# GpSimd side of the expert pipeline: index copies staged a step ahead of the gathers, and the accumulating scatters moved further behind

A Trainium2 kernel in raw Bass, reviewed for correctness before it was run.

## The reference

~~~python
import numpy as np
import jax
import jax.numpy as jnp
def _softmax(x, axis=-1):
    return jax.nn.softmax(x, axis=axis)
def _gelu(x):
    return jax.nn.gelu(x, approximate=True)
def _silu(x):
    return jax.nn.silu(x)
def _sigmoid(x):
    return jax.nn.sigmoid(x)
def _layernorm(x, axis=-1, eps=1e-05):
    m = jnp.mean(x, axis=axis, keepdims=True)
    v = jnp.var(x, axis=axis, keepdims=True)
    return (x - m) / jnp.sqrt(v + eps)
def _scatter_add(tgt, idx, src, axis=0):
    return tgt.at[idx].add(src)
def _segment_sum(src, seg, n):
    return jax.ops.segment_sum(src, seg, n)
kernel_name = 'mk_adaln_d2_jaxref_r8_d861df'
def setup_inputs(seed: int=0):
    np.random.seed(seed)
    _w = jnp.asarray
    def _L0_attn_setup():
        import jax, jax.numpy as jnp
        import numpy as np
        H = 16
        key = jax.random.key(seed)
        k1, k2, k3, k4, k5 = jax.random.split(key, 5)
        B, S, D = (2, 256, 256)
        scale = 1.0 / np.sqrt(D)
        x = jax.random.normal(k1, (B, S, D), dtype=jnp.float32)
        Wq = jax.random.normal(k2, (D, D), dtype=jnp.float32) * scale
        Wk = jax.random.normal(k3, (D, D), dtype=jnp.float32) * scale
        Wv = jax.random.normal(k4, (D, D), dtype=jnp.float32) * scale
        Wo = jax.random.normal(k5, (D, D), dtype=jnp.float32) * scale
        return {'x': x, 'Wq': Wq, 'Wk': Wk, 'Wv': Wv, 'Wo': Wo}
    _L0_attn_in = _L0_attn_setup()
    def _L0_ffn_setup():
        import jax, jax.numpy as jnp
        import numpy as np
        E, TOP_K, D, H = (8, 2, 256, 176)
        B, S = (2, 256)
        key = jax.random.key(seed)
        ks = jax.random.split(key, 8)
        x = jax.random.normal(ks[0], (B, S, D), dtype=jnp.float32)
        gate_w = jax.random.normal(ks[1], (E, D), dtype=jnp.float32) * (1.0 / np.sqrt(D))
        gate_b = jax.random.normal(ks[2], (E,), dtype=jnp.float32) * 0.01
        bias = jnp.zeros((E,), dtype=jnp.float32)
        w1 = jax.random.normal(ks[3], (E, H, D), dtype=jnp.float32) * (1.0 / np.sqrt(D))
        b1 = jax.random.normal(ks[4], (E, H), dtype=jnp.float32) * 0.01
        w2 = jax.random.normal(ks[5], (E, D, H), dtype=jnp.float32) * (1.0 / np.sqrt(H))
        b2 = jax.random.normal(ks[6], (E, D), dtype=jnp.float32) * 0.01
        return {'x': x, 'gate_w': gate_w, 'gate_b': gate_b, 'bias': bias, 'w1': w1, 'b1': b1, 'w2': w2, 'b2': b2}
    _L0_ffn_in = _L0_ffn_setup()
    _L0_c = _w((lambda *s: np.random.randn(*s).astype(np.float32) * 0.05)(2, 256))
    _L0_wmod = _w((lambda *s: np.random.randn(*s).astype(np.float32) * 0.05)(256, 6 * 256) * 256 ** (-0.5))
    def _L1_attn_setup():
        import jax, jax.numpy as jnp
        import numpy as np
        HIDDEN = 256
        HEADS = 16
        HEAD_SIZE = HIDDEN // HEADS
        key = jax.random.key(seed)
        ks = jax.random.split(key, 9)
        s = 1.0 / np.sqrt(HIDDEN)
        inp = {'x': jax.random.normal(ks[0], (2, 256, HIDDEN), dtype=jnp.float32)}
        for i, name in enumerate(['q', 'k', 'v', 'o']):
            inp[f'w{name}'] = jax.random.uniform(ks[1 + 2 * i], (HIDDEN, HIDDEN), jnp.float32, -s, s)
            inp[f'b{name}'] = jax.random.uniform(ks[2 + 2 * i], (HIDDEN,), jnp.float32, -s, s)
        return inp
    _L1_attn_in = _L1_attn_setup()
    def _L1_ffn_setup():
        import jax, jax.numpy as jnp
        import numpy as np
        ALPHA = 1.702
        LIMIT = 7.0
        EPS = 1e-05
        TOP_K = 4
        key = jax.random.key(seed)
        ks = jax.random.split(key, 8)
        B, S, H, I, E = (2, 64, 256, 256, 16)
        return {'x': jax.random.normal(ks[0], (B, S, H), jnp.float32), 'norm_w': jnp.ones((H,), jnp.float32), 'gate_w': jax.random.normal(ks[1], (E, H), jnp.float32) * 0.02, 'gate_b': jax.random.normal(ks[2], (E,), jnp.float32) * 0.02, 'w1': jax.random.normal(ks[3], (E, 2 * I, H), jnp.float32) * 0.02, 'b1': jax.random.normal(ks[4], (E, 2 * I), jnp.float32) * 0.02, 'w2': jax.random.normal(ks[5], (E, H, I), jnp.float32) * 0.02, 'b2': jax.random.normal(ks[6], (E, H), jnp.float32) * 0.02}
    _L1_ffn_in = _L1_ffn_setup()
    _L1_c = _w((lambda *s: np.random.randn(*s).astype(np.float32) * 0.05)(2, 256))
    _L1_wmod = _w((lambda *s: np.random.randn(*s).astype(np.float32) * 0.05)(256, 6 * 256) * 256 ** (-0.5))
    _d = {'L0_attn_x': _L0_attn_in['x'], 'L0_attn_Wq': _L0_attn_in['Wq'], 'L0_attn_Wk': _L0_attn_in['Wk'], 'L0_attn_Wv': _L0_attn_in['Wv'], 'L0_attn_Wo': _L0_attn_in['Wo'], 'L0_ffn_gate_w': _L0_ffn_in['gate_w'], 'L0_ffn_gate_b': _L0_ffn_in['gate_b'], 'L0_ffn_bias': _L0_ffn_in['bias'], 'L0_ffn_w1': _L0_ffn_in['w1'], 'L0_ffn_b1': _L0_ffn_in['b1'], 'L0_ffn_w2': _L0_ffn_in['w2'], 'L0_ffn_b2': _L0_ffn_in['b2'], 'L0_c': _L0_c, 'L0_wmod': _L0_wmod, 'L1_attn_wq': _L1_attn_in['wq'], 'L1_attn_bq': _L1_attn_in['bq'], 'L1_attn_wk': _L1_attn_in['wk'], 'L1_attn_bk': _L1_attn_in['bk'], 'L1_attn_wv': _L1_attn_in['wv'], 'L1_attn_bv': _L1_attn_in['bv'], 'L1_attn_wo': _L1_attn_in['wo'], 'L1_attn_bo': _L1_attn_in['bo'], 'L1_ffn_norm_w': _L1_ffn_in['norm_w'], 'L1_ffn_gate_w': _L1_ffn_in['gate_w'], 'L1_ffn_gate_b': _L1_ffn_in['gate_b'], 'L1_ffn_w1': _L1_ffn_in['w1'], 'L1_ffn_b1': _L1_ffn_in['b1'], 'L1_ffn_w2': _L1_ffn_in['w2'], 'L1_ffn_b2': _L1_ffn_in['b2'], 'L1_c': _L1_c, 'L1_wmod': _L1_wmod}
    _x0 = _d['L0_attn_x']
    _d['L0_attn_x'] = jax.random.normal(jax.random.fold_in(jax.random.key(seed), 1), (2, 512, 256), dtype=_x0.dtype)
    del _x0
    return _d
def reference(L0_attn_x, L0_attn_Wq, L0_attn_Wk, L0_attn_Wv, L0_attn_Wo, L0_ffn_gate_w, L0_ffn_gate_b, L0_ffn_bias, L0_ffn_w1, L0_ffn_b1, L0_ffn_w2, L0_ffn_b2, L0_c, L0_wmod, L1_attn_wq, L1_attn_bq, L1_attn_wk, L1_attn_bk, L1_attn_wv, L1_attn_bv, L1_attn_wo, L1_attn_bo, L1_ffn_norm_w, L1_ffn_gate_w, L1_ffn_gate_b, L1_ffn_w1, L1_ffn_b1, L1_ffn_w2, L1_ffn_b2, L1_c, L1_wmod):
    def _L0_attn_ref(x, Wq, Wk, Wv, Wo):
        import jax, jax.numpy as jnp
        import numpy as np
        H = 16
        B, S, D = x.shape
        hd = D // H
        def split_heads(t):
            return t.reshape(B, S, H, hd).transpose(0, 2, 1, 3)
        q = split_heads(x @ Wq.T)
        k = split_heads(x @ Wk.T)
        v = split_heads(x @ Wv.T)
        scores = jnp.einsum('bhqd,bhkd->bhqk', q, k) / jnp.sqrt(jnp.asarray(hd, x.dtype))
        causal = jnp.tril(jnp.ones((S, S), dtype=bool))
        scores = jnp.where(causal, scores, -jnp.inf)
        attn = jax.nn.softmax(scores, axis=-1)
        out = jnp.einsum('bhqk,bhkd->bhqd', attn, v)
        out = out.transpose(0, 2, 1, 3).reshape(B, S, D)
        return out @ Wo.T
    def _L0_ffn_ref(x, gate_w, gate_b, bias, w1, b1, w2, b2):
        import jax, jax.numpy as jnp
        import numpy as np
        E, TOP_K, D, H = (8, 2, 256, 176)
        B, S = (2, 256)
        b, s, d = x.shape
        xf = x.reshape(-1, d)
        scores = xf @ gate_w.T + gate_b + bias
        top_scores, top_idx = jax.lax.top_k(scores, TOP_K)
        gates = jax.nn.softmax(top_scores, axis=-1)
        comb = jnp.sum(jax.nn.one_hot(top_idx, E, dtype=gates.dtype) * gates[..., None], axis=1)
        h = jax.nn.silu(jnp.einsum('td,ehd->teh', xf, w1) + b1)
        y = jnp.einsum('teh,edh->ted', h, w2) + b2
        out = jnp.einsum('ted,te->td', y, comb)
        return out.reshape(b, s, d)
    def _L1_attn_ref(x, wq, bq, wk, bk, wv, bv, wo, bo):
        import jax, jax.numpy as jnp
        import numpy as np
        HIDDEN = 256
        HEADS = 16
        HEAD_SIZE = HIDDEN // HEADS
        B, S, H = x.shape
        nh, hd = (HEADS, HEAD_SIZE)
        def proj(w, b):
            y = jnp.einsum('bsh,dh->bsd', x, w) + b
            return y.reshape(B, S, nh, hd).transpose(0, 2, 1, 3)
        q = proj(wq, bq)
        k = proj(wk, bk)
        v = proj(wv, bv)
        scores = jnp.einsum('bhqd,bhkd->bhqk', q, k) / jnp.sqrt(jnp.float32(hd))
        causal = jnp.tril(jnp.ones((S, S), dtype=bool))
        scores = jnp.where(causal, scores, -jnp.inf)
        attn = jax.nn.softmax(scores, axis=-1)
        ctx = jnp.einsum('bhqk,bhkd->bhqd', attn, v)
        ctx = ctx.transpose(0, 2, 1, 3).reshape(B, S, H)
        return jnp.einsum('bsh,dh->bsd', ctx, wo) + bo
    def _L1_ffn_ref(x, norm_w, gate_w, gate_b, w1, b1, w2, b2):
        import jax, jax.numpy as jnp
        import numpy as np
        ALPHA = 1.702
        LIMIT = 7.0
        EPS = 1e-05
        TOP_K = 4
        B, S, H = x.shape
        M = B * S
        E = gate_w.shape[0]
        xf = x.reshape(M, H)
        t = xf * jax.lax.rsqrt(jnp.mean(xf * xf, axis=-1, keepdims=True) + EPS) * norm_w
        logits = t @ gate_w.T + gate_b
        vals, idx = jax.lax.top_k(logits, TOP_K)
        gates_k = jax.nn.softmax(vals, axis=-1)
        G = jnp.zeros((M, E), x.dtype).at[jnp.arange(M)[:, None], idx].set(gates_k)
        h = jnp.einsum('mh,eoh->emo', t, w1) + b1[:, None, :]
        a = jnp.minimum(h[..., ::2], LIMIT)
        b = jnp.clip(h[..., 1::2], -LIMIT, LIMIT)
        act = a * jax.nn.sigmoid(ALPHA * a) * (b + 1.0)
        y = jnp.einsum('emi,edi->emd', act, w2) + b2[:, None, :]
        delta = jnp.einsum('me,emd->md', G, y)
        return x + delta.reshape(B, S, H)
    x = L0_attn_x
    mod = (_silu(L0_c) @ L0_wmod).reshape(L0_c.shape[0], 6, 1, -1)
    sa, ca, ga, sb, cb, gb = (mod[:, 0], mod[:, 1], mod[:, 2], mod[:, 3], mod[:, 4], mod[:, 5])
    ga = (2 * (ga >= 0) - 1) * jnp.maximum(jnp.abs(ga), 0.25)
    gb = (2 * (gb >= 0) - 1) * jnp.maximum(jnp.abs(gb), 0.25)
    h = _layernorm(x, axis=-1) * (1 + ca) + sa
    x = x + ga * _L0_attn_ref(h, L0_attn_Wq, L0_attn_Wk, L0_attn_Wv, L0_attn_Wo)
    h = _layernorm(x, axis=-1) * (1 + cb) + sb
    x = x + gb * _L0_ffn_ref(h, L0_ffn_gate_w, L0_ffn_gate_b, L0_ffn_bias, L0_ffn_w1, L0_ffn_b1, L0_ffn_w2, L0_ffn_b2)
    mod = (_silu(L1_c) @ L1_wmod).reshape(L1_c.shape[0], 6, 1, -1)
    sa, ca, ga, sb, cb, gb = (mod[:, 0], mod[:, 1], mod[:, 2], mod[:, 3], mod[:, 4], mod[:, 5])
    ga = (2 * (ga >= 0) - 1) * jnp.maximum(jnp.abs(ga), 0.25)
    gb = (2 * (gb >= 0) - 1) * jnp.maximum(jnp.abs(gb), 0.25)
    h = _layernorm(x, axis=-1) * (1 + ca) + sa
    x = x + ga * _L1_attn_ref(h, L1_attn_wq, L1_attn_bq, L1_attn_wk, L1_attn_bk, L1_attn_wv, L1_attn_bv, L1_attn_wo, L1_attn_bo)
    h = _layernorm(x, axis=-1) * (1 + cb) + sb
    x = x + gb * _L1_ffn_ref(h, L1_ffn_norm_w, L1_ffn_gate_w, L1_ffn_gate_b, L1_ffn_w1, L1_ffn_b1, L1_ffn_w2, L1_ffn_b2)
    return x
_drawn_inputs = setup_inputs
def setup_inputs(seed=0):
    import zlib
    import numpy as np
    out = dict(_drawn_inputs(seed))
    spreads = {'L0_ffn_bias': (0.0, 0.1), 'L1_ffn_norm_w': (1.0, 0.6)}
    factors = {'L0_ffn_gate_b': 7.588,
     'L0_ffn_b1': 8.0,
     'L0_ffn_b2': 8.0,
     'L1_attn_wq': 8.0,
     'L1_attn_bq': 8.0,
     'L1_attn_wk': 8.0,
     'L1_attn_bk': 64.0,
     'L1_attn_wv': 5.143,
     'L1_attn_bv': 8.0,
     'L1_attn_wo': 4.575,
     'L1_attn_bo': 6.428,
     'L1_ffn_gate_w': 8.0,
     'L1_ffn_gate_b': 8.0,
     'L1_ffn_w1': 7.596,
     'L1_ffn_b1': 8.0,
     'L1_ffn_w2': 7.396,
     'L1_ffn_b2': 62.05}
    for name, (base, spread) in spreads.items():
        noise = np.random.default_rng([zlib.crc32(name.encode()), seed]).standard_normal(out[name].shape)
        drawn = base * np.exp(spread * noise) if base else spread * noise
        out[name] = jnp.asarray(drawn.astype(out[name].dtype))
    for name, factor in factors.items():
        out[name] = (out[name] * factor).astype(out[name].dtype)
    return out
~~~

## The kernel before

This version passed the check below.

Parts that the change does not touch are left out, as marked.

~~~python
from contextlib import ExitStack
import concourse.bass as bass
from concourse import mybir
P = 128
D = 256
KD = D // P
B = 2
S = 512
T = B * S
NT = T // P
TB = S // P
H = 16
HD = D // H
HG = 4
NG = B * H // HG
TERMS = 6
QSIDE = [0, 0, 1, 0, 2, 1]
KSIDE = [0, 1, 0, 2, 0, 1]
SROWS = TERMS * HD
MROWS = SROWS + 2
EPS = 1e-5
LN_CLAMP = 0.25
PK = [0, 512, 1024, 896]
PTW = 1280
BIG_NEG = -1e30
F32 = mybir.dt.float32
BF16 = mybir.dt.bfloat16
I32 = mybir.dt.int32
U32 = mybir.dt.uint32
ALU = mybir.AluOpType
ACT = mybir.ActivationFunctionType
AX = mybir.AxisListType
EXPERTS = [8, 16]
TOPK = [2, 4]
HB = [192, 512]
HK = [96, 128]
HALF = 256
ALPHA = 1.702
LIMIT = 7.0
SLOTS_T = [(T * k - e) // P + e for e, k in zip(EXPERTS, TOPK)]
WROW = [2 * HB[l] + 2 * D for l in range(2)]
BROW = [HB[l] + D for l in range(2)]
UNROLL = 4
STEADY = 7
TILES_BEFORE = [[16 * sum(len(range(r, n, 4)) for n in SLOTS_T[:l]) for r in range(4)] for l in range(3)]
TILES_TO = [0, SLOTS_T[0]]
CONST_W = P + 16 + 8 + 256 + 48 + P + NT + 1
MT = 48
BIG_W = 16 * WROW[1]
def build_kernel(nc, dram, out):
    with ExitStack() as ctx:
        def sb(name, shape, dt=F32):
            return ctx.enter_context(nc.sbuf_tensor(name, shape, dt))
        def sem(name):
            return ctx.enter_context(nc.semaphore(name))
        def sems(name, n=2):
            return [sem(f"{name}{i}") for i in range(n)]
        x = sb("x", [P, NT, D])
        big = sb("big", [P, BIG_W])
        ptm = sb("ptm", [P, 2 * HG * PTW])
        tok = sb("tok", [P, NT, D])
        feat = sb("feat", [P, KD, T])
        modbc = sb("modbc", [P, B, 4, D])
        parts = sb("parts", [P, 2, 2, 3, S], BF16)
        tok_flat = tok[:, :, :].rearrange("p t c -> p (t c)")
        qkf = tok_flat[:, 0:2 * S].rearrange("p (n t) -> p n t", n=2)
        rest = tok_flat[:, 2 * S:3 * S]
        wqkv = sb("wqkv", [P, KD, 3 * D])
        wo = sb("wo", [P, KD, D])
        ctxden = sb("ctxden", [P, 2, S])
        consts = sb("consts", [P, CONST_W])
        constb_f = ptm[:, 0:3 * P]
        constb = sb("constb", [P, 3, P], BF16)
        cT = sb("cT", [P, 2, KD, B])
        silc = sb("silc", [P, 2, KD, B])
        silb = ptm[:, 4096:4096 + KD * B * P].rearrange("p (k b n) -> p k b n", k=KD, b=B)
        modcol = sb("modcol", [P, 2, 4, B])
        rows = sb("rows", [P, 3, D])
        qkb = sb("qkb", [P, 4])
        qkb4 = sb("qkb4", [P, 4])
        gbias = sb("gbias", [P, 3, 16])
        gw = sb("gw", [P, 2, KD, 16])
        stats = sb("stats", [P, NT, 6])
        mv = sb("mv", [P, NT, 2])
        rstd = sb("rstd", [P, NT])
        vareps = sb("vareps", [P, NT])
        neghalf = sb("neghalf", [P, NT])
        sumsq = sb("sumsq", [P, NT])
        mx = sb("mx", [P, 2, 16])
        mneg = sb("mneg", [P, 2, 32], BF16)
        mT = sb("mT", [32, 2, P], BF16)
        rden = sb("rden", [P, 2, 16])
        tmp = sb("tmp", [P, 2, D])
        parts_flat = parts[:, :, :, :, :].rearrange("p a b c d -> p (a b c d)")
        bfull = parts_flat[0:16, 0:2 * BROW[1]].bitcast(F32)
        bparts = parts_flat[0:16, 2 * BROW[1]:5 * BROW[1]].rearrange("p (r c) -> p r c", r=3)
        logit = sb("logit", [P, NT, 16])
        top8 = sb("top8", [P, NT, 8])
        idx8 = sb("idx8", [P, NT, 8], U32)
        idf = sb("idf", [P, NT, 4])
        feat_flat = feat[:, :, :].rearrange("p k t -> p (k t)")
        onehot = feat_flat[:, 0:NT * 4 * 16]
        picked = feat_flat[:, NT * 4 * 16:NT * 4 * 16 + 48 * 16]
        chosen = sb("chosen", [P, NT * 16], BF16)
        gate = sb("gate", [P, NT, 4])
        gexp = sb("gexp", [P, NT, 4])
        gsum = sb("gsum", [P, NT])
        grec = sb("grec", [P, NT])
        ntile = sb("ntile", [P, 16])
        excl = sb("excl", [P, 16])
        incl = sb("incl", [P, 16])
        slot = sb("slot", [P, NT * 16])
        slotf = sb("slotf", [P, NT * 4])
        place = sb("place", [P, NT * 4])
        first = sb("first", [P, NT * 4])
        slot_i = sb("slot_i", [P, NT * 4], I32)
        token_f = sb("token_f", [P, MT])
        token = sb("token", [P, MT], U32)
        weight = sb("weight", [P, MT])
        token_in = sb("token_in", [P, 4], U32)
        token_out = sb("token_out", [P, 4], U32)
        tef = sb("tef", [1, 48])
# ... lines 123 to 132 left out
        o = 16 * BROW[1] // 2
        xt = ptm[:, o:o + 4 * D].rearrange("p (r c) -> p r c", r=4)
        o += 4 * D
        xtT = ptm[:, o:o + 2 * D].rearrange("p (r k c) -> p r k c", r=2, k=KD)
# ... lines 137 to 164 left out
        bank = [ctx.enter_context(nc.psum_tensor(f"bank{i}", [P, 1024], F32)) for i in range(2)]
        bank += [ctx.enter_context(nc.psum_tensor(f"bank{i}", [P, 512], F32)) for i in range(2, 6)]
        ps = [bank[0][:, 0:512], bank[0][:, 512:1024], bank[1][:, 0:512], bank[1][:, 512:1024]]
        ps += [bank[i][:, :] for i in range(2, 6)]
        xs = [nc.dram_tensor(f"token_rows{l}", [T + P, D], F32, kind="Internal") for l in range(2)]
        acc = [[nc.dram_tensor(f"sums{l}_{a}", [T + P, D], F32, kind="Internal") for a in range(2)] for l in range(2)]
# ... lines 171 to 222 left out
        tile_of = sems("tile_of")
        token_picked = sem("token_picked")
        sum_picked = sem("sum_picked")
        placed_ps = sems("placed_ps")
        acc_loaded = sems("acc_loaded")
        rms_in = sem("rms_in")
        rms_out = sem("rms_out")
        tok_ready = sems("tok_ready")
        xt_loaded = sems("xt_loaded", 4)
        xT_ps = sems("xT_ps")
        xT_sb = sems("xT_sb")
# ... lines 234 to 246 left out
        def moe_w1(l, k, e):
            v = big[:, 0:EXPERTS[l] * WROW[l]].rearrange("p (e c) -> p e c", e=EXPERTS[l])
            return v[:, bass.ds(e, 1), k * HB[l]:(k + 1) * HB[l]].rearrange("p a b -> p (a b)")
        def moe_w2(l, k, e):
            v = big[:, 0:EXPERTS[l] * WROW[l]].rearrange("p (e c) -> p e c", e=EXPERTS[l])
            lo = 2 * HB[l] + k * D
            return v[0:HK[l], bass.ds(e, 1), lo:lo + D].rearrange("p a b -> p (a b)")
        def moe_bias(l, lo, hi, e):
            v = brows[0:3, 0:EXPERTS[l] * BROW[l]].rearrange("p (e c) -> p e c", e=EXPERTS[l])
            return v[:, bass.ds(e, 1), lo:hi].rearrange("p a b -> p (a b)")
        A_CHUNKS = [(0, 0, 4), (1, 0, 4), (2, 0, 2), (2, 2, 2), (3, 0, 2), (3, 2, 2)]
        NA = len(A_CHUNKS)
        B_CHUNKS = []
# ... lines 260 to 262 left out
        NB = len(B_CHUNKS)
        def a_view(c):
# ... lines 265 to 269 left out
            return full.rearrange("p (j w) -> p j w", j=2)[:, :, 0:w]
        def tile_at(ii, off):
            return 4 * ii + off, off % 4, ii + off // 4
        def qkv_fills():
            for b in range(B):
                yield from (("q", b, 0), ("k", b, 0), ("v", b, 0), ("v", b, 1), ("q", b, 1), ("k", b, 1))
        FILLS = list(qkv_fills())
# ... lines 277 to 296 left out
        def _(sp):
# ... lines 298 to 311 left out
            for l in range(2):
                for a in range(2):
                    nc.sync.dma_start(acc[l][a][:, :].rearrange("(t p) c -> p t c", p=P),
                                      zeros[:, :].unsqueeze(1).broadcast_to([P, NT + 1, D])).then_inc(zeroed, 16)
                nc.sync.dma_start(xs[l][T:T + P, :], zeros[:, :]).then_inc(zeroed, 16)
            def send_maxima(l, g):
                sp.wait_ge(mT_ready[l], g + 1)
                hl = (g % 2) * HG
                for r in range(2):
                    nc.sync.dma_start(
                        qr[SROWS + r:SROWS + r + 1, (g // 2) % 2, hl:hl + HG, :],
                        mT[r * 16:(r + 1) * 16, g % 2, :]).then_inc(m_rows[l][g % 2], 16)
            for l in range(2):
                spread_unit(sp, nc.sync, l, 0)
                spread_unit(sp, nc.sync, l, 1)
                if l == 1:
                    nc.sync.dma_start(big[:, 0:half], dram["moe1"][:, 0:half]).then_inc(ld_w_lo[1], 16)
                for g in range(NG):
                    send_maxima(l, g)
                for u in range(4):
                    sp.wait_ge(spread[u], 16 * 2 * TERMS * (l + 1))
                nc.sync.dma_start(bfull[0:EXPERTS[l], 0:BROW[l]], dram[f"bias{l}"]).then_inc(ld_bias[l], 16)
                if l == 1:
                    sp.wait_ge(pv_ps[1], NG)
                    nc.sync.dma_start(big[:, half:BIG_W], dram["moe1"][:, half:BIG_W]).then_inc(ld_w_hi, 16)
                else:
                    sp.wait_ge(qkv_ps[0], len(FILLS))
                    nc.sync.dma_start(wqkv[:, :, :], dram["wqkv"][1]).then_inc(ld_wqkv[1], 16)
                    sp.wait_ge(b_ps[0], NB * NG)
                    nc.sync.dma_start(wmods[1], dram["wmod"][1]).then_inc(ld_mod[1], 16)
                sp.wait_ge(bparts_ready[l], 1)
                sp.wait_ge(pv_ps[l], NG)
                for r in range(3):
                    nc.sync.dma_start(
                        brows[r:r + 1, 0:EXPERTS[l] * BROW[l]].rearrange("p (e c) -> p e c", e=EXPERTS[l]),
                        bparts[0:EXPERTS[l], r, 0:BROW[l]]).then_inc(brows_ready[l], 16)
                for b in range(B):
                    sp.wait_ge(tok_ready[l], b + 1)
                    nc.sync.dma_start(xs[l][b * S:(b + 1) * S, :].rearrange("(t p) c -> p t c", p=P),
                                      tok[:, b * TB:(b + 1) * TB, :]).then_inc(rows_stored[l], 16)
                if l == 0:
                    sp.wait_ge(wo_ps[0], NT // 2)
                    nc.sync.dma_start(wo[:, :, :], dram["wo"][1]).then_inc(ld_wo[1], 16)
                for r in range(4):
                    sp.wait_ge(y_summed[r], TILES_BEFORE[l + 1][r])
                for b in range(B):
                    for a in range(2):
                        nc.sync.dma_start(acc_in[:, a, b * TB:(b + 1) * TB, :],
                                          acc[l][a][b * S:(b + 1) * S, :].rearrange("(t p) c -> p t c", p=P)
                                          ).then_inc(acc_loaded[b], 16)
            for b in range(B):
                sp.wait_ge(x_new[1], b + 1)
                nc.sync.dma_start(out[b * S:(b + 1) * S, :].rearrange("(t p) c -> p t c", p=P),
                                  x[:, b * TB:(b + 1) * TB, :]).then_inc(stored, 16)
            sp.wait_ge(stored, 16 * B)
        @block.gpsimd
        def _(pool):
            nc.gpsimd.memset(zeros[:, :], 0.0).then_inc(set_up, 1)
            nc.gpsimd.memset(neghalf[:, :], -0.5).then_inc(pool_own, 1)
            pool.wait_ge(pool_own, 1)
            def inverse_root(l, which, b):
                pool.wait_ge(var_ready[l][which], b + 1)
                c = slice(b * TB, (b + 1) * TB)
                nc.gpsimd.tensor_tensor(rstd[:, c], vareps[:, c], neghalf[:, c], ALU.pow).then_inc(rstd_ready[l][which], 1)
            for l in range(2):
                inverse_root(l, 0, 0)
                inverse_root(l, 0, 1)
                spread_unit(pool, nc.gpsimd, l, 2)
                spread_unit(pool, nc.gpsimd, l, 3)
                for b in range(B):
                    inverse_root(l, 1, b)
                    if l == 1:
                        c = slice(b * TB, (b + 1) * TB)
                        pool.wait_ge(rms_in, b + 1)
                        nc.gpsimd.tensor_tensor(rstd[:, c], vareps[:, c], neghalf[:, c], ALU.pow).then_inc(rms_out, 1)
                def gather(ii, off):
                    i, r, _ = tile_at(ii, off)
                    if not (isinstance(i, int) and i < 4):
                        pool.wait_ge(xT_ps[l], i - 3)
                    nc.gpsimd.tensor_copy(token_in[:, r:r + 1], token[:, bass.ds(i, 1)]).then_inc(token_picked, 1)
                    pool.wait_ge(token_picked, TILES_TO[l] + i + 1)
                    nc.gpsimd.indirect_dma_start(
                        out=xt[:, r, :], out_offset=None, in_=xs[l][:, :],
                        in_offset=bass.IndirectOffsetOnAxis(ap=token_in[:, r:r + 1], axis=0)).then_inc(xt_loaded[r], 16)
                def add_rows(ii, off):
                    i, r, rnd = tile_at(ii, off)
                    pool.wait_ge(y_sb[l], i + 1)
                    if not (isinstance(i, int) and i < 2):
                        _, r2, rnd2 = tile_at(ii, off - 2)
                        pool.wait_ge(y_summed[r2], TILES_BEFORE[l][r2] + 16 * rnd2 + 16)
                    nc.gpsimd.tensor_copy(token_out[:, r:r + 1], token[:, bass.ds(i, 1)]).then_inc(sum_picked, 1)
                    pool.wait_ge(sum_picked, TILES_TO[l] + i + 1)
                    nc.gpsimd.indirect_dma_start(
                        out=acc[l][off % 2][:, :],
                        out_offset=bass.IndirectOffsetOnAxis(ap=token_out[:, r:r + 1], axis=0),
                        in_=yt[:, r, :], in_offset=None, compute_op=ALU.add).then_inc(y_summed[r], 16)
                def pool_step(ii, off):
                    n = SLOTS_T[l]
                    known = isinstance(ii, int)
                    if not known or off < n:
                        gather(ii, off)
                    if not known or 0 <= off - 4 < n:
                        add_rows(ii, off - 4)
                pool.wait_ge(zeroed, 16 * 6)
                pool.wait_ge(rows_stored[l], 16 * B)
                pool.wait_ge(slots_ready[l], 1)
                for s in range(STEADY):
                    pool_step(0, s)
                with pool.Fori(0, (SLOTS_T[l] - STEADY) // UNROLL) as ii:
                    for q in range(UNROLL):
                        pool_step(ii, STEADY + q)
                for s in range(SLOTS_T[l], SLOTS_T[l] + 4):
                    pool_step(0, s)
        @block.scalar
        def _(act):
            act.wait_ge(ld_const, 48)
            nc.scalar.activation(silc[:, :, :, :].rearrange("p l k b -> p (l k b)"),
                                 cT[:, :, :, :].rearrange("p l k b -> p (l k b)"), ACT.Silu).then_inc(silu_done, 1)
            def move_transposed(l, which):
                for b in range(B):
                    for k in range(KD):
                        n = KD * b + k
                        if which == 0:
                            act.wait_ge(mod_sb[l], 1)
                        act.wait_ge(tr_ps[l][which], n + 1)
                        dst, src = feat[:, k, b * S:(b + 1) * S], ps[4 + n % 2]
                        if which == 0:
                            nc.scalar.activation(dst, src, ACT.Identity, scale=modcol[:, l, 2 + k, b:b + 1],
                                                 bias=modcol[:, l, k, b:b + 1]).then_inc(feat_ready[l][which], 1)
                        else:
                            nc.scalar.activation(dst, src, ACT.Copy).then_inc(feat_ready[l][which], 1)
            for l in range(2):
                move_transposed(l, 0)
                m = 0
                if l == 1:
                    act.wait_ge(qkb_done, 1)
                for n, (kind, b, u) in enumerate(FILLS):
                    if kind == "v" and l == 1:
                        continue
                    act.wait_ge(qkv_ps[l], n + 1)
                    src = ps[n % 4]
                    if kind == "v":
                        t = b * TB + 2 * u
                        nc.scalar.activation(vaug[:, t:t + 2, :, 0:HD],
                                             src.rearrange("p (t h d) -> p t h d", t=2, h=H), ACT.Copy).then_inc(v_ready[l], 1)
                        continue
                    side = 0 if kind == "q" else 1
                    unit = 2 * b + u
                    scale = HD ** -0.5 if side == 0 else 1.0
                    bias = 0.0 if l == 0 else qkb4[:, 2 * side + u:2 * side + u + 1]
                    if m >= 2:
                        act.wait_ge(parts_ready[l], m - 1)
                    if unit >= 2:
                        act.wait_ge(spread[unit - 2], 16 * 2 * TERMS * (l + 1))
                    nc.scalar.activation(qkf[:, side, :], src, ACT.Identity, scale=scale, bias=bias).then_inc(act_own, 1)
                    nc.scalar.activation(parts[:, side, unit % 2, 0, :], src, ACT.Identity, scale=scale,
                                         bias=bias).then_inc(qkf_ready[l], 1)
                    m += 1
                def move_context(g):
                    act.wait_ge(pv_ps[l], g + 1)
                    if g >= 2:
                        act.wait_ge(c_tr[l], g - 1)
                    nc.scalar.activation(ctxden[:, g % 2, :], ps[6], ACT.Copy).then_inc(ctxden_ready[l], 1)
                for s in range(NG + 2):
                    if 0 <= s - 2 < NG:
                        move_context(s - 2)
                    g = s - 1
                    if not 0 <= g < NG:
                        continue
                    for c, pieces in enumerate(B_CHUNKS):
                        n = NB * g + c
                        if c == 0 and g >= 2:
                            act.wait_ge(pv_ps[l], g - 1)
                        act.wait_ge(b_ps[l], n + 1)
                        src = ps[4 + c % 2]
                        j, k, _ = pieces[0]
                        if k == 2:
                            dst = pt[:, g % 2, j:j + 2, PK[2]:PK[2] + 256]
                            src = src.rearrange("p (j q) -> p j q", j=2)
                        else:
                            dst = pt[:, g % 2, j, PK[k]:PK[k] + 512]
                        nc.scalar.activation(dst, src, ACT.Exp).then_inc(b_exp[l], 1)
                move_transposed(l, 1)
                move_transposed(l, 2)
                act.wait_ge(gexp_in[l], 1)
                nc.scalar.activation(gexp[:, :, 0:TOPK[l]], gexp[:, :, 0:TOPK[l]], ACT.Exp).then_inc(gexp_done[l], 1)
                def act_x(ii, off):
                    i, _, _ = tile_at(ii, off)
                    act.wait_ge(xT_ps[l], i + 1)
                    if not (isinstance(i, int) and i < 2):
                        act.wait_ge(h_ps[l], i - 1)
                    nc.scalar.activation(xtT[:, off % 2, :, :].rearrange("p k c -> p (k c)"),
                                         ps[off % 2][:, 0:D], ACT.Copy).then_inc(xT_sb[l], 1)
                def act_hid(ii, off):
                    i, _, _ = tile_at(ii, off)
                    if l == 0:
                        act.wait_ge(h_ps[l], i + 1)
                        if not (isinstance(i, int) and i < 2):
                            act.wait_ge(hT_ps[l], i - 1)
                        nc.scalar.activation(hid[:, off % 2, 0:HB[0]], ps[2 + off % 2][:, 0:HB[0]],
# ... lines 512 to 516 left out
                def act_hT(ii, off):
                    i, _, _ = tile_at(ii, off)
                    act.wait_ge(hT_ps[l], i + 1)
                    if not (isinstance(i, int) and i < 2):
                        act.wait_ge(y_ps[l], i - 1)
                    nc.scalar.activation(hidT[:, off % 2, :, :].rearrange("p k c -> p (k c)"),
                                         ps[4 + off % 2][:, 0:D], ACT.Copy).then_inc(hT_sb[l], 1)
                def act_y(ii, off):
                    i, r, rnd = tile_at(ii, off)
                    act.wait_ge(y_ps[l], i + 1)
                    if not (isinstance(i, int) and i < 4):
                        act.wait_ge(y_summed[r], TILES_BEFORE[l][r] + 16 * rnd)
                    nc.scalar.activation(yt[:, r, :], ps[6 + off % 2][:, 0:D], ACT.Copy,
                                         scale=weight[:, bass.ds(i, 1)]).then_inc(y_sb[l], 1)
                def act_step(ii, off):
                    n = SLOTS_T[l]
                    known = isinstance(ii, int)
                    if l == 1 and (not known or off < n):
                        act_x(ii, off)
                    if not known or 0 <= off - 1 < n:
                        act_hid(ii, off - 1)
                    if l == 1 and (not known or 0 <= off - 2 < n):
                        act_hT(ii, off - 2)
                    if not known or 0 <= off - 3 < n:
                        act_y(ii, off - 3)
                for s in range(STEADY):
                    act_step(0, s)
                with act.Fori(0, (SLOTS_T[l] - STEADY) // UNROLL) as ii:
                    for q in range(UNROLL):
                        act_step(ii, STEADY + q)
                for s in range(SLOTS_T[l], SLOTS_T[l] + 3):
                    act_step(0, s)
        @block.vector
        def _(dve):
# ... lines 551 to 570 left out
            def modulation(l):
                dve.wait_ge(mod_ps[l], 1)
                link(nc.vector.tensor_copy(modcol[:, l, 0:2, :].rearrange("p c b -> p (c b)"), ps[7][:, 0:4]))
                nc.vector.tensor_scalar(modcol[:, l, 2:4, :].rearrange("p c b -> p (c b)"), ps[7][:, 4:8], 1.0,
                                        None, ALU.add).then_inc(mod_sb[l], 1)
                for b in range(B):
                    gb = modbc[:, b, 3, :] if l == 0 else gb_next[:, b, :]
# ... lines 578 to 580 left out
                    settle()
                    link(nc.vector.tensor_scalar(tmp[:, :, :], tmp[:, :, :], 1.0, None, ALU.subtract))
                    for r, (src, dst) in enumerate(gates):
                        count(nc.vector.tensor_tensor(dst, src, tmp[:, r, :], ALU.mult))
# ... lines 585 to 587 left out
                    count(nc.vector.tensor_copy(modbc[:, b, 1, :], ps[2 * b][:, D:2 * D]))
                    count(nc.vector.tensor_scalar(modbc[:, b, 2, :], ps[2 * b + 1][:, 0:D], 1.0, None, ALU.add))
                    settle()
                    dve.sem_inc(mod_sb[l], 1)
            def normalise(l, which, b):
# ... lines 593 to 598 left out
                c = slice(b * TB, (b + 1) * TB)
                nc.vector.tensor_scalar(vareps[:, c], mv[:, c, 1], EPS, None, ALU.add).then_inc(var_ready[l][which], 1)
                dve.wait_ge(rstd_ready[l][which], b + 1)
                for t in range(b * TB, (b + 1) * TB):
# ... lines 603 to 606 left out
            for l in range(2):
                if l == 1:
                    dve.wait_ge(ld_small, 64)
                    link(nc.vector.tensor_scalar(qkb4[:, 0:2], qkb[:, 0:2], HD ** -0.5, None, ALU.mult))
                    nc.vector.tensor_copy(qkb4[:, 2:4], qkb[:, 2:4]).then_inc(qkb_done, 1)
                for b in range(B):
# ... lines 613 to 645 left out
                def split_maxima(g):
                    dve.wait_ge(a_max[l], NA * (g + 1))
                    link(nc.vector.tensor_scalar(mneg[:, g % 2, 0:16], mx[:, g % 2, :], -1.0, None, ALU.mult))
                    nc.vector.scalar_tensor_tensor(mneg[:, g % 2, 16:32], mx[:, g % 2, :], -1.0, mneg[:, g % 2, 0:16],
                                                   ALU.mult, ALU.subtract).then_inc(m_ready[l], 1)
# ... lines 651 to 696 left out
                for b in range(B):
# ... lines 698 to 705 left out
                    if l == 1:
                        t4 = xt
                        link(nc.vector.tensor_tensor(t4, tok[:, rng, :],
                                                     modbc[:, b, 3, :].unsqueeze(1).broadcast_to(wide), ALU.mult))
# ... lines 710 to 722 left out
                E, K = EXPERTS[l], TOPK[l]
# ... lines 724 to 742 left out
                ch = chosen[:, 0:NT * E].rearrange("p (t e) -> p t e", t=NT)
                with nc.allow_low_precision(reason="zeros and ones"):
                    nc.vector.tensor_reduce(ch, oh.rearrange("p t k e -> p t e k"), AX.X, ALU.add).then_inc(chosen_ready[l], 1)
                gk = gexp[:, :, 0:K]
# ... lines 747 to 768 left out
                link(nc.vector.tensor_copy(slot_i[:, 0:NT * K], slotf[:, 0:NT * K]))
                link(nc.vector.tensor_scalar(slot_i[:, 0:NT * K], slot_i[:, 0:NT * K], P - 1, None, ALU.bitwise_and))
                link(nc.vector.tensor_copy(place[:, 0:NT * K], slot_i[:, 0:NT * K]))
                link(nc.vector.tensor_tensor(first[:, 0:NT * K], slotf[:, 0:NT * K], place[:, 0:NT * K], ALU.subtract))
                link(nc.vector.tensor_scalar(first[:, 0:NT * K], first[:, 0:NT * K], 1.0 / P, None, ALU.mult))
                n = SLOTS_T[l]
                dve.wait_ge(brows_ready[l], 48)
                at_p = at_place[:, 0:NT * K * P].rearrange("p (n c) -> p n c", n=NT * K)
                at_t = at_tile[:, 0:NT * K * 2 * MT].rearrange("p (n a c) -> p n a c", n=NT * K, a=2)
                for t in range(NT):
# ... lines 779 to 785 left out
                    settle()
                    link(nc.vector.tensor_scalar(at_t[:, c, 0, :], at_t[:, c, 1, :], left[:, t:t + 1], None, ALU.mult))
                    nc.vector.tensor_tensor(at_t[:, c, 1, :], at_t[:, c, 1, :],
                                            gate[:, t, 0:K].unsqueeze(2).broadcast_to([P, K, MT]),
# ... lines 790 to 793 left out
                link(nc.vector.tensor_reduce(tef[:, 0:n], pk, AX.X, ALU.add))
                link(nc.vector.tensor_scalar(tef[:, 0:n], tef[:, 0:n], float(E - 1), None, ALU.min))
                link(nc.vector.tensor_copy(te[:, 0:n], tef[:, 0:n]))
                dve.wait_ge(placed_ps[l], 1)
# ... lines 798 to 800 left out
                link(nc.vector.tensor_tensor(token_f[:, :], token_f[:, :], sums[:, 0, :], ALU.subtract))
                nc.vector.tensor_scalar(token[:, :], token_f[:, :], float(T), None, ALU.add).then_inc(slots_ready[l], 1)
                if l == 0:
                    spread_silu(1)
                def dve_x(ii, off):
                    i, _, _ = tile_at(ii, off)
                    dve.wait_ge(xT_ps[l], i + 1)
                    if not (isinstance(i, int) and i < 2):
                        dve.wait_ge(h_ps[l], i - 1)
                    nc.vector.tensor_copy(xtT[:, off % 2, :, :].rearrange("p k c -> p (k c)"),
                                          ps[off % 2][:, 0:D]).then_inc(xT_sb[l], 1)
                def dve_hT(ii, off):
                    i, _, _ = tile_at(ii, off)
                    dve.wait_ge(hT_ps[l], i + 1)
                    if not (isinstance(i, int) and i < 2):
                        dve.wait_ge(y_ps[l], i - 1)
                    nc.vector.tensor_copy(hidT[0:HK[0], off % 2, :, :].rearrange("p k c -> p (k c)"),
                                          ps[4 + off % 2][0:HK[0], 0:D]).then_inc(hT_sb[l], 1)
                def dve_gate(ii, off):
                    i, _, _ = tile_at(ii, off)
                    r = off % 2
                    early = isinstance(i, int) and i < 2
                    dve.wait_ge(h_ps[l], i + 1)
                    if not early:
                        dve.wait_ge(hid_ready[l], i - 1)
                        dve.wait_ge(hT_ps[l], i - 1)
                    nc.vector.tensor_scalar(ga_[:, r, :], ps[2 + r][:, 0:HALF], LIMIT, None, ALU.min).then_inc(sig_in, 1)
                    nc.vector.tensor_scalar(gb_[:, r, :], ps[2 + r][:, HALF:2 * HALF], LIMIT, -LIMIT, ALU.min,
                                            ALU.max).then_inc(h_read, 1)
# ... lines 830 to 835 left out
                def dve_step(ii, off):
                    n = SLOTS_T[l]
                    known = isinstance(ii, int)
                    if l == 0:
                        if not known or off < n:
                            dve_x(ii, off)
                        if not known or 0 <= off - 2 < n:
                            dve_hT(ii, off - 2)
                    elif not known or 0 <= off - 1 < n:
                        dve_gate(ii, off - 1)
                for s in range(STEADY):
                    dve_step(0, s)
                with dve.Fori(0, (SLOTS_T[l] - STEADY) // UNROLL) as ii:
                    for q in range(UNROLL):
                        dve_step(ii, STEADY + q)
                for s in range(SLOTS_T[l], SLOTS_T[l] + 3):
                    dve_step(0, s)
                if l == 0:
# ... lines 854 to 865 left out
        def _(pe):
            def modulation(l):
# ... lines 868 to 870 left out
                if l == 1:
                    pe.wait_ge(y_sb[0], SLOTS_T[0])
                    pe.wait_ge(xT_sb[0], SLOTS_T[0])
                    pe.wait_ge(hid_ready[0], SLOTS_T[0])
                for c in range(4):
                    for k in range(KD):
# ... lines 877 to 897 left out
            for l in range(2):
# ... lines 899 to 1003 left out
                E, K = EXPERTS[l], TOPK[l]
# ... lines 1005 to 1031 left out
                def pe_x(ii, off):
                    i, r, rnd = tile_at(ii, off)
                    pe.wait_ge(xt_loaded[r], TILES_BEFORE[l][r] + 16 * rnd + 16)
                    if not (isinstance(i, int) and i < 2):
                        pe.wait_ge(xT_sb[l], i - 1)
                    for k in range(KD):
                        last = nc.tensor.transpose(ps[off % 2][:, k * P:(k + 1) * P], xt[:, r, k * P:(k + 1) * P], ident)
                    last.then_inc(xT_ps[l], 1)
                def expert_of(i):
                    return pe.value_load(te[0:1, bass.ds(i, 1)], min_val=0, max_val=E - 1)
                def pe_h(ii, off):
                    i, _, _ = tile_at(ii, off)
                    e = expert_of(i)
                    dst = ps[2 + off % 2][:, 0:HB[l]]
                    if not (isinstance(i, int) and i < 2):
                        pe.wait_ge(h_free, i - 1)
                    nc.tensor.matmul(dst, ones_b[0:3, :], moe_bias(l, 0, HB[l], e), start=True, stop=False)
# ... lines 1049 to 1052 left out
                def pe_hT(ii, off):
                    i, _, _ = tile_at(ii, off)
                    pe.wait_ge(hid_ready[l], i + 1)
                    if not (isinstance(i, int) and i < 2):
                        pe.wait_ge(hT_sb[l], i - 1)
                    for k in range(2):
# ... lines 1059 to 1061 left out
                def pe_y(ii, off):
                    i, _, _ = tile_at(ii, off)
                    e = expert_of(i)
                    dst = ps[6 + off % 2][:, 0:D]
                    if not (isinstance(i, int) and i < 2):
                        pe.wait_ge(y_sb[l], i - 1)
                    nc.tensor.matmul(dst, ones_b[0:3, :], moe_bias(l, HB[l], BROW[l], e), start=True, stop=False)
# ... lines 1069 to 1072 left out
                def pe_step(ii, off):
                    n = SLOTS_T[l]
                    known = isinstance(ii, int)
                    if not known or off < n:
                        pe_x(ii, off)
                    if not known or 0 <= off - 1 < n:
                        pe_h(ii, off - 1)
                    if not known or 0 <= off - 2 < n:
                        pe_hT(ii, off - 2)
                    if not known or 0 <= off - 3 < n:
                        pe_y(ii, off - 3)
                pe.wait_ge(slots_ready[l], 1)
                pe.wait_ge(brows_ready[l], 48)
                pe.wait_ge(ld_w_lo[l], 16)
                if l == 1:
                    pe.wait_ge(ld_w_hi, 16)
                for s in range(STEADY):
                    pe_step(0, s)
                with pe.Fori(0, (SLOTS_T[l] - STEADY) // UNROLL) as ii:
                    for q in range(UNROLL):
                        pe_step(ii, STEADY + q)
                for s in range(SLOTS_T[l], SLOTS_T[l] + 3):
                    pe_step(0, s)
def _by_k(w, np):
# ... lines 1097 to 1119 left out
def kernel(**inputs):
    import numpy as np
    import concourse.bacc as bacc
    from concourse.bass_utils import run_bass_kernel_spmd
    a = {k: np.asarray(v) for k, v in inputs.items()}
# ... lines 1125 to 1134 left out
    consts[:, 2 * P + 328 + NT] = np.arange(P)
    row, col = np.arange(P)[:, None], np.arange(P)[None, :]
    constb = np.concatenate([np.eye(P), np.where(col > row, BIG_NEG, 0.0), row < col], 1).astype(np.float32)
    def pad16(v):
# ... lines 1139 to 1167 left out
    dram = {k[3:-5]: nc.dram_tensor(k, v.shape, mybir.dt.from_np(v.dtype), kind="ExternalInput").ap()
            for k, v in arrays.items()}
    out = nc.dram_tensor("out_dram", (T, D), F32, kind="ExternalOutput").ap()
# ... lines 1171 to 1174 left out
~~~

## The change

The change takes the gather's wait for a fresh index copy out of GpSimd's critical path in the expert loop. Each step copies the token column for the next tile's gather before issuing its own gather, so the copy completes while other work goes on. The accumulating scatter moves from four steps behind the gather to `LAG = 7`, so its inputs are normally ready when GpSimd reaches it. The unrolled prologue grows to `POOL_STEADY = 11` to keep loop offsets non-negative, and the trip counts and the tail are adjusted to match.

~~~diff
--- before.py
+++ after.py
@@ -41,8 +41,10 @@
 WROW = [2 * HB[l] + 2 * D for l in range(2)]
 BROW = [HB[l] + D for l in range(2)]
 UNROLL = 4
 STEADY = 7
+LAG = 7
+POOL_STEADY = 11
 TILES_BEFORE = [[16 * sum(len(range(r, n, 4)) for n in SLOTS_T[:l]) for r in range(4)] for l in range(3)]
 TILES_TO = [0, SLOTS_T[0]]
 CONST_W = P + 16 + 8 + 256 + 48 + P + NT + 1
 MT = 48
@@ -383,45 +385,58 @@
                     if l == 1:
                         c = slice(b * TB, (b + 1) * TB)
                         pool.wait_ge(rms_in, b + 1)
                         nc.gpsimd.tensor_tensor(rstd[:, c], vareps[:, c], neghalf[:, c], ALU.pow).then_inc(rms_out, 1)
-                def gather(ii, off):
+                def pick_in(ii, off):
                     i, r, _ = tile_at(ii, off)
                     if not (isinstance(i, int) and i < 4):
                         pool.wait_ge(xT_ps[l], i - 3)
                     nc.gpsimd.tensor_copy(token_in[:, r:r + 1], token[:, bass.ds(i, 1)]).then_inc(token_picked, 1)
-                    pool.wait_ge(token_picked, TILES_TO[l] + i + 1)
-                    nc.gpsimd.indirect_dma_start(
-                        out=xt[:, r, :], out_offset=None, in_=xs[l][:, :],
-                        in_offset=bass.IndirectOffsetOnAxis(ap=token_in[:, r:r + 1], axis=0)).then_inc(xt_loaded[r], 16)
-                def add_rows(ii, off):
-                    i, r, rnd = tile_at(ii, off)
+                def pick_out(ii, off):
+                    i, r, _ = tile_at(ii, off)
                     pool.wait_ge(y_sb[l], i + 1)
                     if not (isinstance(i, int) and i < 2):
                         _, r2, rnd2 = tile_at(ii, off - 2)
                         pool.wait_ge(y_summed[r2], TILES_BEFORE[l][r2] + 16 * rnd2 + 16)
                     nc.gpsimd.tensor_copy(token_out[:, r:r + 1], token[:, bass.ds(i, 1)]).then_inc(sum_picked, 1)
-                    pool.wait_ge(sum_picked, TILES_TO[l] + i + 1)
+                def gather(off):
+                    r = off % 4
+                    nc.gpsimd.indirect_dma_start(
+                        out=xt[:, r, :], out_offset=None, in_=xs[l][:, :],
+                        in_offset=bass.IndirectOffsetOnAxis(ap=token_in[:, r:r + 1], axis=0)).then_inc(xt_loaded[r], 16)
+                def add_rows(off):
+                    r = off % 4
                     nc.gpsimd.indirect_dma_start(
                         out=acc[l][off % 2][:, :],
                         out_offset=bass.IndirectOffsetOnAxis(ap=token_out[:, r:r + 1], axis=0),
                         in_=yt[:, r, :], in_offset=None, compute_op=ALU.add).then_inc(y_summed[r], 16)
                 def pool_step(ii, off):
                     n = SLOTS_T[l]
                     known = isinstance(ii, int)
-                    if not known or off < n:
-                        gather(ii, off)
-                    if not known or 0 <= off - 4 < n:
-                        add_rows(ii, off - 4)
+                    gathers = not known or off < n
+                    adds = not known or 0 <= off - LAG < n
+                    i, _, _ = tile_at(ii, off)
+                    if gathers:
+                        pool.wait_ge(token_picked, TILES_TO[l] + i + 1)
+                    if adds:
+                        pick_out(ii, off - LAG)
+                        pool.wait_ge(sum_picked, TILES_TO[l] + i - LAG + 1)
+                    if not known or off + 1 < n:
+                        pick_in(ii, off + 1)
+                    if gathers:
+                        gather(off)
+                    if adds:
+                        add_rows(off - LAG)
                 pool.wait_ge(zeroed, 16 * 6)
                 pool.wait_ge(rows_stored[l], 16 * B)
                 pool.wait_ge(slots_ready[l], 1)
-                for s in range(STEADY):
+                pick_in(0, 0)
+                for s in range(POOL_STEADY):
                     pool_step(0, s)
-                with pool.Fori(0, (SLOTS_T[l] - STEADY) // UNROLL) as ii:
+                with pool.Fori(0, (SLOTS_T[l] - POOL_STEADY) // UNROLL) as ii:
                     for q in range(UNROLL):
-                        pool_step(ii, STEADY + q)
-                for s in range(SLOTS_T[l], SLOTS_T[l] + 4):
+                        pool_step(ii, POOL_STEADY + q)
+                for s in range(SLOTS_T[l], SLOTS_T[l] + LAG):
                     pool_step(0, s)
         @block.scalar
         def _(act):
             act.wait_ge(ld_const, 48)
~~~

## The check

The check is the build for the chip, then a run in the instruction-level simulator with its race detector on. The run must end, and the outputs must be finite and agree with the reference within bounds. The ways it can end:

A. it passes
B. a data race: two accesses to the same memory (SBUF, PSUM or DRAM) that nothing orders, a PSUM bank conflict among them
C. a semaphore race: a wait that different increments can meet, or an increment or clear that is not ordered with a wait and can change what the wait sees
D. deadlock or hang: instructions wait on each other for ever, whether the build finds the cycle, the simulator stops, or the run times out
E. NaN or inf turns up in an output or on the way
F. wrong values: finite, but they differ from the reference by more than the check allows
G. a read of memory that was never written or still holds another tile's data, or an access out of bounds
H. the build refuses the kernel: no space, an operand or instruction that the hardware rules do not allow, or a check of the builder such as low-precision accumulation
I. the chip stops the program with an error

## The review, before the run

**Trip counts.** `SLOTS_T` is 2040//128 + 8 = 23 and 4080//128 + 16 = 47. With `POOL_STEADY = 11` the loops run 3 and 9 trips and cover steps 11..22 and 11..46 exactly. The tail `range(SLOTS_T[l], SLOTS_T[l] + LAG)` adds tiles 16..22 and 40..46. Gathers and adds therefore number exactly n per layer.

**`sum_picked`.** `pick_out` runs once per tile, n per layer. The wait `TILES_TO[l] + i - LAG + 1` names the copy just issued. Safe.

**`token_picked`.** This count deserves the least trust.
- `pick_in(0, 0)` runs before the prologue, and each step then runs `pick_in(ii, off + 1)` under `if not known or off + 1 < n`.
- Inside `Fori`, `known` is false, so the bound is not tested. On layer 0's last trip, ii = 2 and off = 14, so the copy is for tile 4*2 + 15 = 23, which does not exist.
- Layer 0 thus makes 24 increments, while `TILES_TO = [0, SLOTS_T[0]]` still gives layer 1 a base of 23.

In layer 1, the copy for tile i raises the count to 24 + i + 1 = 25 + i. Step i waits for 23 + i + 1 = 24 + i, which is already met by the previous copy.

At layer 1, step 0, the count stands at 24 from the surplus copy. `pick_in(0, 0)` is issued and `wait_ge(token_picked, 24)` passes at once. `pick_in(0, 1)` is issued, and then `gather(0)` reads `token_in[:, 0:1]`. No wait covers the write of that column. Steps 1 to 3 have the same gap, and no `pick_out` runs in steps 0 to 6 to wait on a later copy.

Program order on one queue does not close this. The Trainium skill's GPSIMD Engine Reference says that consecutive Pool instructions are not a barrier between the cores and that a dependent read needs the producer's semaphore. The old code waited for each copy's own count between copy and DMA.

**Bounds of the surplus copy.** It reads `token[:, 23]` or `token[:, 47]`. `token` has `MT = 48` columns, all written by DVE, so the read is in bounds and defined. It overwrites `token_in[:, 3:4]` only after `xT_ps >= 20`, when tile 19's gather is finished. No wait specific to this read precedes DVE's layer 1 rewrite of `token`; only later copies on the same engine follow it. That is a second, weaker exposure.

**`xt` reuse.** `pick_in(i)` still waits for `xT_ps >= i - 3` before `gather(i)` on the same queue, so tile i - 4 has been transposed. Safe.

**`token_out`, `yt`, `acc`.** `pick_out(i)` waits for tile i - 2's `y_summed`. By induction this covers tile i - 4's use of the same `token_out` column and the previous add into the same `acc` parity. ACT waits for tile i - 4's sum before it rewrites `yt[:, r, :]`. Loop offsets 4..7 keep r and the parity right. Safe.

**Deadlock.** Pool step s needs `y_sb` of tile s - 7 and `xT_ps` of tile s - 3. Both depend only on gathers up to s - 3. `act_y(i)` needs the add of tile i - 4, issued at Pool step i + 3. That step needs tile i transposed, which PE does before `pe_y(i)`. No cycle. The surplus wait, `xT_ps >= 20` or `>= 44`, is met.

**Semaphore race.** All `token_picked` increments come from one in-order engine, so the count is deterministic. The wait simply names the wrong copy.

**Values.** If the tiny copy happens to finish first, the numbers are right. Otherwise a gather uses a stale index column. The race detector should object before any comparison.

**Build.** Register arithmetic has the same form as before, and shapes and dtypes are unchanged.

Chances: A 5%, B 83%, C 5%, D 1%, E 0.5%, F 3%, G 1%, H 1%, I 0.5%.

Forecast: B

## The result

The version failed with a data race.

~~~text
RaceCondition: Single-core race (core 0)
READ(token_in) without proper synchronization with prior op WRITE(token_in) which is Pool instruction #159, but this READ is only synchronized with Pool instructions through #158.
Prior Instruction I-587 :  PL TensorCopy wait:S[slots_ready1]>=1 out=[dt.uint32@token_in_set:[[4, 128], [1, 1]]] in=[dt.uint32@token_set:[[48, 128], [1, 1]]]  update:S[token_picked]++1
Current Instruction I-592 :  PL DMACopy out=[dt.float32@ptm_set+6144:[[10240, 128], [1, 256]]] in=[dt.float32@token_rows1_set:[[256, 1152], [1, 256]], dt.uint32@token_in_set:[[4, 128], [1, 1]], R[Pool_last_index_590]] queue=qPoolDynamic mode=Copy oob_is_err=True cce_op=AluOpType.bypass single_packet=False ant_dge_precooked=False  update:S[xt_loaded0]+=16
~~~

## The repair

A later version passed the same check. Against the failing version:

~~~diff
--- before.py
+++ after.py
@@ -410,19 +410,19 @@
                         out_offset=bass.IndirectOffsetOnAxis(ap=token_out[:, r:r + 1], axis=0),
                         in_=yt[:, r, :], in_offset=None, compute_op=ALU.add).then_inc(y_summed[r], 16)
                 def pool_step(ii, off):
                     n = SLOTS_T[l]
                     known = isinstance(ii, int)
                     gathers = not known or off < n
                     adds = not known or 0 <= off - LAG < n
                     i, _, _ = tile_at(ii, off)
                     if gathers:
-                        pool.wait_ge(token_picked, TILES_TO[l] + i + 1)
+                        pool.wait_ge(token_picked, TILES_TO[l] + l + i + 1)
                     if adds:
                         pick_out(ii, off - LAG)
                         pool.wait_ge(sum_picked, TILES_TO[l] + i - LAG + 1)
                     if not known or off + 1 < n:
                         pick_in(ii, off + 1)
                     if gathers:
                         gather(off)
                     if adds:
                         add_rows(off - LAG)
~~~

## Why

**The fault.** The pipelined version issues one index copy per layer more than the layer has tiles, while `TILES_TO` counts tiles. In `pool_step`, the next tile's copy is guarded by `if not known or off + 1 < n:`. Inside `Fori`, `known` is false, so the bound is not tested.

**Layer 0 counts.**
- `pick_in(0, 0)` copies tile 0.
- Prologue steps 0..10 copy tiles 1..11.
- The loop makes (23 - 11)//4 = 3 trips. Its steps 11..22 copy tiles 12..23. On the last trip, ii = 2 and off = 14, so the tile is 4*2 + 15 = 23, one past the last.
- In the tail `off + 1 < n` is false, so nothing more is copied.

`token_picked` therefore ends at 24, while `TILES_TO = [0, SLOTS_T[0]]` gives layer 1 a base of 23.

**Layer 1, step 0.** The copy for tile i raises the count to 24 + i + 1 = 25 + i. The wait `pool.wait_ge(token_picked, TILES_TO[l] + i + 1)` asks for 24 + i, one copy too early. At step 0 it asks for 24, which the surplus copy has already met. The order is then:
1. `pick_in(0, 0)` is issued.
2. The wait passes at once.
3. `pick_in(0, 1)` is issued.
4. `gather(0)` reads `token_in[:, 0:1]`, and no wait covers step 1.

**The message.** I-587 is a Pool TensorCopy with `wait:S[slots_ready1]>=1` that writes the first column of `token_in` and increments `token_picked`: layer 1's `pick_in(0, 0)`. I-592 is a DMACopy from `token_rows1` that increments `xt_loaded0`. Its output is at `ptm_set+6144`, and 16*BROW[1]//2 = 16*768//2 = 6144, which is where `xt` row 0 starts. It is layer 1's `gather(0)`. The detector says the read is covered through Pool instruction #158, while the write is #159.

**How far it reaches.** By the same arithmetic, steps 1 to 6 of layer 1 also lack cover. From step 7 on, `pick_out` is issued after the copy that `gather` needs, and the `sum_picked` wait on it implies that copy. The report names only step 0; no message shown concerns the other steps. Layer 0 is sound, since its base of 0 is exact.

**The repair.** The one changed line makes the wait `TILES_TO[l] + l + i + 1`. For layer 0 nothing changes. For layer 1 it asks for 23 + 1 + i + 1 = 25 + i, exactly the count after tile i's own copy. That copy is always issued earlier, by `pick_in(0, 0)` or by step i - 1, so the wait can be met. It also precedes `pick_in(ii, off + 1)`, so no later copy can meet it.

This cures the fault: the DMA now waits for the write it reads. The repaired version passed the same check.

The surplus copy remains. It reads `token[:, 23]` or `token[:, 47]`, both inside `MT = 48`. It overwrites column 3 of `token_in` only after `xT_ps` shows tile 19 or 43 transposed. The term `l` works because exactly one surplus copy is made per earlier layer. Testing the bound inside the loop would be another route, not run.

**Not settled.** The evidence does not show whether stale indices would actually have been read, nor which line #158 is.

## On a chip

Whether it could do harm is not settled: the Trainium skill's GPSIMD Engine Reference says consecutive Pool instructions do not order the Q7 cores against each other, and that a read of partitions another core wrote needs the producer's semaphore. By the code, if the copy were late, `gather(0)` of layer 1 would use the indices left in column 0 by layer 0's tile 20 and fetch the wrong rows silently. No chip run is shown, so whether the short copy could lose is open.

## The review in hindsight

The forecast and its cause were right. The deciding step was running the `pick_in` guard on the last `Fori` trip with numbers ("the copy is for tile 4*2 + 15 = 23, which does not exist") and carrying the surplus into layer 1's base. It then named `gather(0)` of layer 1, which is the access pair in the message.

Two details are off. "Steps 1 to 3 have the same gap" stops too soon. Steps 4 to 6 have it as well, because the `xT_ps` wait inside `pick_in` concerns an older tile's transpose, not the current copy. The review's own remark that no `pick_out` runs in steps 0 to 6 gives the right range.

The "second, weaker exposure" on `token` is not a real one. The surplus copy precedes later `token_out` copies whose `sum_picked` counts are waited for, and the layer's `y_summed` totals follow those. DVE's wait for the loaded sums is in lines left out, but the printed `normalise` also waits in layer 1 for `rstd_ready[1]`, which Pool increments after that copy on its own queue. The repaired version keeps the surplus copy and passed.

## What to carry to other kernels

When a producer is moved one step ahead inside a loop with a runtime index, count its increments over the last trip, because a bound tested only for known indices lets one extra through. Then check every later phase that builds its wait values on a fixed total for the same semaphore: one surplus increment makes each wait there pass one producer early. An indirect DMA that reads what a copy on the same GpSimd queue wrote still needs an explicit drain between them, or a wait that the copy's completion, or that of a later compute instruction on that in-order engine, must meet.
